# A change to a kernel

A Trainium2 kernel in Tile. Each change is traced through the code before it is run; then its result is given, and at the end why.

## The inputs

From the reference program:

~~~python
kernel_name = 'mk_adaln_ffn_d1_seqx_r2_178a76'
~~~

The reference program's inputs, by name, type and shape:

~~~text
x: float32 [2, 2048, 512]
cond_1024: float32 [2, 512]
L0_cond_weight: float32 [512, 512]
L0_ffn_gate_w: float32 [2, 512]
L0_ffn_w1: float32 [2, 512, 2048]
L0_ffn_b1: float32 [2, 2048]
L0_ffn_w2: float32 [2, 2048, 512]
L0_ffn_b2: float32 [2, 512]
L0_ffn_sw1: float32 [512, 2048]
L0_ffn_sb1: float32 [2048]
L0_ffn_sw2: float32 [2048, 512]
L0_ffn_sb2: float32 [512]
~~~

## The kernel

This version passes the check below. Parts that the changes do not touch are left out, as marked.

~~~python
import math
from contextlib import ExitStack
import concourse.bass as bass
import concourse.tile as tile
from concourse import mybir
from concourse.bass import ts
from concourse._compat import with_exitstack
F32 = mybir.dt.float32
I32 = mybir.dt.int32
AF = mybir.ActivationFunctionType
ALU = mybir.AluOpType
@with_exitstack
# ... lines 13 to 27 left out
):
    nc = tc.nc
    P = 128
    D, N = xT.shape
# ... lines 32 to 35 left out
    KD = D // P
    K2 = KD // 2
    T = 512
# ... lines 39 to 45 left out
    U = 2 * T
    NU = N // U
    NLARGE = NU - 1
    MID = NLARGE * U
# ... lines 50 to 59 left out
    box = {}
    const = ctx.enter_context(tc.tile_pool(name="const", bufs=1))
    wpool = ctx.enter_context(tc.tile_pool(name="wpool", bufs=3))
    work = ctx.enter_context(tc.tile_pool(name="work", bufs=1))
    dram = ctx.enter_context(tc.tile_pool(name="dram", bufs=1, space=bass.MemoryType.DRAM))
    psum = ctx.enter_context(tc.tile_pool(name="psum", bufs=4, space=bass.MemoryType.PSUM))
    def bank(tag, name):
        return psum.tile([P, T], F32, tag=tag, name=name)
    def io(name, shape=None):
        return work.tile(shape or [P, D], F32, tag="io", name=name, bufs=4)
    zs_all = work.tile([P, 7, K2, T], F32, tag="zs", name="zs_all")
    B11, T1, T2, T4, B21, B22, B12 = range(7)
    def zslot(i, W=T):
        return zs_all[:, i].rearrange("p k w -> p (k w)")[:, : K2 * W].rearrange("p (k w) -> p k w", k=K2)
    zD = dram.tile([N + P, D], F32, name="zD")
    zTD = [dram.tile([P, KD, U], F32, name=f"zTD{u}") for u in range(NU)]
# ... lines 76 to 80 left out
    LV = ("A11", "A12", "A22", "S1", "S2", "S3", "S4")
# ... lines 82 to 88 left out
    cw_sb = wpool.tile([P, KD, D], F32, tag="w2", name="cw_sb")
# ... lines 90 to 92 left out
    def load_xT(u, queue=nc.sync):
        xt[u] = work.tile([P, KD, U], F32, tag=f"h{u % 2}", name=f"xt{u}")
# ... lines 95 to 98 left out
    xt[0] = work.tile([P, KD, U], F32, tag="h0", name="xt0")
# ... lines 100 to 117 left out
    for _ in range(9):
# ... lines 119 to 125 left out
    before = const.tile([P, P], F32, name="before")
# ... lines 127 to 142 left out
    def sums(o, a11, a12, a21, a22):
# ... lines 144 to 152 left out
    cws = work.tile([P, B, KD, D], F32, tag="O", name="cws")
# ... lines 154 to 159 left out
    def sums0(b, tile):
        sums([tile[:, i] for i in range(4)], *halves(cws[:, b]))
        return tile
    modulate(0, (slice(0, half),))
    cwS = {0: wpool.tile([P, 4, K2, K2 * P], F32, tag="w2", name="cwS0")}
    cw2 = wpool.tile([P, KD, D], F32, tag="w2", name="cw2")
    dd = const.tile([P, KD, B], F32, name="dd")
    bsum = const.tile([P, KD], F32, name="bsum")
    def modulation_parts():
# ... lines 169 to 174 left out
        vr = work.tile([P, D], F32, tag="zrow", name="vr", bufs=2)
# ... lines 176 to 194 left out
    gdiff = work.tile([P, D], F32, tag="zrow", name="gdiff", bufs=2)
    def split_twice(todo):
        steps, held = [], {}
        def job(i, load, q, keep_sums, keep, keep_parts, then):
            def group(x, y):
                sums([y[:, : x(0, 0).shape[1], n] for n in range(4)],
# ... lines 201 to 203 left out
                    held[i] = wpool.tile([P, 4, D], F32, tag="w2", name="jobr")
                    load(held[i])
                return held[i]
            def first():
# ... lines 208 to 210 left out
                S = held["S"] = [
                    work.tile([P, 2, 2, D // 2], F32, tag="cs", name=f"jobs{l}", bufs=2) for l in range(2)
                ]
                a, b = slice(0, D // 2), slice(D // 2, D)
                sums([S[l // 2][:, l % 2] for l in range(4)],
# ... lines 216 to 219 left out
            def of_sums(l):
                S = held["S"][l]
                if l == 0:
                    y = work.tile([P, 2, 4, P], F32, tag="zp", name="y0")
                else:
                    y = work.tile([P, 2, 4, P], F32, tag="cr", name="y1", bufs=2)
                group(lambda k, m: S[:, :, k, ts(m, P)], y)
                keep(3 + 2 * l, 2, y)
            def of_blocks(l0):
                r = held[i]
                if l0 == 0:
                    y = work.tile([P, 2, 4, P], F32, tag="cr", name="yb", bufs=2)
                else:
                    y = work.tile([P, 1, 4, P], F32, tag="zrow", name="yc", bufs=2)
                rj = r.rearrange("p (j k) d -> p j k d", k=2)
                if l0 == 0:
                    part = lambda k, m, to=D // 2: rj[:, :, k, m * P : to]
                    n = 2
                else:
                    part = lambda k, m, to=D: rj[:, 1:2, k, D // 2 + m * P : to]
# ... lines 240 to 243 left out
            steps.append((4, first))
            steps.append((2.5, lambda: of_blocks(0)))
            steps.append((1.5, lambda: of_blocks(2)))
            if then:
                steps.append((4, lambda: then(q, held[i])))
            steps.append((2.5, lambda: of_sums(0)))
            steps.append((2.5, lambda: of_sums(1)))
        loads = []
        for i, j in enumerate(todo):
            job(i, *j)
        return loads[0], steps
    def job_w1(e, q):
# ... lines 256 to 263 left out
        def keep_parts(l0, n, x):
            to = w1E[e, q, :, l0 : l0 + n]
            nc.sync.dma_start(to[:, :, 0], x(0, 0)[:, :, :P])
            nc.sync.dma_start(to[:, :, 5:7].rearrange("p l m h -> p l (m h)"), x(1, 0))
# ... lines 268 to 279 left out
    def zeros_add(e, q, r):
        if q == 0:
            part[e] = work.tile([P, D], F32, tag="zrow", name=f"part{e}", bufs=2)
# ... lines 283 to 302 left out
    def split_hooks(n, wait):
        begin_first, steps = split_twice([split_jobs.pop(0) for _ in range(n)])
        total = sum(c for c, _ in steps)
        slots = 2 * (H2 - 1) - 2
        state = [0, 0.0]
        def step():
            for f in zero_late[:]:
                zero_late.remove(f)
# ... lines 311 to 315 left out
            while steps and state[1] + steps[0][0] / 2 <= upto:
                cost, f = steps.pop(0)
                state[1] += cost
                f()
        hooks = {c: [step] for c in range(H2 - 1)}
        hooks.update({("in", c): [step] for c in range(H2 - 1)})
        return hooks
# ... lines 323 to 325 left out
    def rows_of(u, j, tag="pa"):
        pt = bank(tag, f"pt{u}_{j}")
        for k in range(KD):
            nc.tensor.transpose(pt[:, ts(k, P)], zt[u][:, k, ts(j, P)], ident)
        zr = io(f"zr{u}_{j}")
        nc.scalar.copy(zr, pt)
        junk = work.tile([P, D], F32, tag="zp", name=f"junk{u}_{j}")
        c = u * (U // P) + j
        nc.vector.scalar_tensor_tensor(
            junk, zr, 1.0, gdiff, ALU.mult, ALU.mult, accum_out=score[:, c : c + 1],
        )
        nc.gpsimd.dma_start(zD[ts(c, P), :], zr)
    def z_sums(W=T, now=True):
        z = [zslot(i, W) for i in range(7)]
        steps = [
# ... lines 341 to 343 left out
        if now:
            for f in steps:
                f()
        return steps
    def quarter_sums(t, x):
        Q = x.shape[2] // 2
# ... lines 350 to 355 left out
        for slot, k, t in ((B11, 0, 0), (B21, K2, 0), (B22, K2, T), (B12, 0, T))[which]:
            nc.gpsimd.dma_start(zslot(slot), zTD[u][:, k : k + K2, t : t + T])
    lo, hi, t0, t1 = slice(0, K2), slice(K2, KD), slice(0, T), slice(T, U)
    def z_unit(u):
        b = u * U // (N // B)
        x_ = xt[u]
        z_ = zt[u] = work.tile([P, KD, U], F32, tag=f"h{2 + u % 2}", name=f"zt{u}")
# ... lines 363 to 366 left out
        x1, x2, x4 = (
            work.tile([P, K2, T], F32, tag=tag, name=f"x{i}_{u}", bufs=2)
            for i, tag in ((1, "cr"), (2, "cr"), (4, "cs"))
        )
        def product(tag, j, a, x, ps=None):
            start = ps is None
            if rows:
                rows_of(u - 1, rows.pop(0), "po" if j in (6, 7, 4, 3) else "pa")
# ... lines 375 to 383 left out
        def temps(tag):
            return [work.tile([P, T], F32, tag=tag, name=f"z{tag}{u}_{i}", bufs=2) for i in range(K2)]
# ... lines 386 to 388 left out
        p1 = product("po", 1, a11, x11)
        for i in range(K2):
            nc.scalar.copy(c1[i], p1[i])
# ... lines 392 to 394 left out
        if u == 0:
            modulate(0, (slice(half, D),))
            nc.vector.tensor_add(s1, a21, a22)
            sub_(x1, x12, x11)
            sub_(s2, s1, a11)
            sub_(s3, a11, a21)
            sub_(x2, x22, x1)
            sub_(x12, x22, x12)
            sub_(s4, a12, s2)
            sub_(x4, x21, x2)
        else:
            sub_(x1, x12, x11)
            sub_(x2, x22, x1)
            sub_(x12, x22, x12)
            sub_(x4, x21, x2)
        product("po", 2, a12, x21, p1)
        def rest1():
            for i in range(K2):
                scaled(z_[:, i, t0], p1[i], i)
        def rest5(p5):
            for i in range(K2):
                nc.vector.tensor_add(z_[:, K2 + i, t1], p5[i], u3[i])
                scaled(z_[:, K2 + i, t1], z_[:, K2 + i, t1], K2 + i)
        if u == 0:
            p5 = product("po", 5, s1, x1)
            next(modulation)
        p6 = product("pa", 6, s2, x2)
        for i in range(K2):
            nc.vector.tensor_add(u2[i], p6[i], c1[i])
# ... lines 424 to 426 left out
        p7 = product("pa", 7, s3, x12)
        for i in range(K2):
            nc.vector.tensor_add(u3[i], p7[i], u2[i])
        if u == 0:
            next(modulation)
        if u == NU - 1:
            z_sums()
            first[0][1]()
        if u > 0:
            p5 = product("po", 5, s1, x1)
        rest5(p5)
        if u == 0:
            modulate(1)
        if u == NU - 1:
            first[1][1]()
        if u == 1:
            cwS[1] = sums0(1, wpool.tile([P, 4, K2, K2 * P], F32, tag="w2", name="cwS1"))
        p4 = product("pa", 4, a22, x4)
        for i in range(K2):
            nc.vector.tensor_add(z_[:, K2 + i, t0], p4[i], u3[i])
            scaled(z_[:, K2 + i, t0], z_[:, K2 + i, t0], K2 + i)
        nc.gpsimd.dma_start(zTD[u][:, :, t0], z_[:, :, t0])
        product("po", 3, s4, x22, p5)
        for i in range(K2):
            nc.vector.tensor_add(z_[:, i, t1], p5[i], u2[i])
            scaled(z_[:, i, t1], z_[:, i, t1], i)
        nc.gpsimd.dma_start(zTD[u][:, :, t1], z_[:, :, t1])
        for j in rows:
            rows_of(u - 1, j)
# ... lines 456 to 462 left out
    def pair_blocks(wa, wb):
        at = {
            "A11": (wa, 0), "S1": (wa, 2), "S2": (wa, 4), "S3": (wa, 6),
            "A12": (wb, 0), "A22": (wb, 2), "S4": (wb, 4),
        }
        return {l: w[:, i : i + K2] for l, (w, i) in at.items()}
    def made_of(a1, keep=None):
        def made(c):
            wa, wb = pair_tiles(f"m_{c}")
            a21 = work.tile([P, K2, P], F32, tag="hs", name=f"a21_{c}", bufs=2)
# ... lines 473 to 477 left out
            def make():
                sums([w[l] for l in LV[3:]], w["A11"], w["A12"], a21, w["A22"])
                if keep is not None:
                    to = keep(c)
                    nc.gpsimd.dma_start(to[:, 2:8], wa[:, 2:8])
                    nc.gpsimd.dma_start(to[:, 12:14], wb[:, 4:6])
# ... lines 484 to 487 left out
    for c in range(H2):
        for at, k, half_ in ((0, 0, 0), (8, K2, 0), (10, K2, H2)):
            copies.append((s1W[c, :, at : at + 2], shared_a1(c + half_)[:, k : k + K2, :]))
# ... lines 491 to 497 left out
    first = []
    for u in range(NU):
        if u == NU - 1:
            first += [made(c) for c in range(2)]
        z_unit(u)
        if u + 2 < NU:
# ... lines 504 to 515 left out
    def sort_parts():
# ... lines 517 to 566 left out
        box["tab"] = tab_i
        yield
        def step(acc, r, at, by, name):
            jump = small(name, [P, NB])
            nc.vector.tensor_scalar(jump, r, at, by, ALU.is_ge, ALU.mult)
            nc.vector.tensor_add(acc, acc, jump)
        def line(name, of, by, plus):
            v = small(name)
            nc.vector.tensor_scalar(v, of, by, plus, ALU.mult, add)
# ... lines 576 to 581 left out
        by = line("by0", ua, -1.0, float(MID + T))
        nc.vector.tensor_sub(by, by, tb)
        step(pos0, r0, ua, by, "j0")
        at = small("at1")
        nc.vector.tensor_add(at, ua, tb)
        step(pos0, r0, at, line("by1", pc2, -1.0, 2.0 * P), "j1")
# ... lines 588 to 590 left out
        at = line("at2", ua, -1.0, float(MID))
        step(pos, r1, at, tb, "j2")
        at3 = line("at3", at, 1.0, float(T))
# ... lines 594 to 624 left out
        box["idx"] = idx
# ... lines 626 to 632 left out
    def run_late(n, ahead=2):
        begin_late(n)
        for _ in range(min(n, len(late))):
            late.pop(0)[0]()
        begin_late(ahead)
    def unit(name, W, src, bias, row, hooks, after):
        V = 2 * W
        def half_bank(tag, name):
            return bank(tag, name)[:, :W]
        weights, a2, d2, first_ws, split, split1 = src
        h11, h22, h12 = (
            work.tile([P, H2, W], F32, tag=f"h{i}", name=f"h{i}{name}") for i in (0, 1, 3)
        )
        h21 = None
        def end_before(part):
            nonlocal h21
            for f in box.get("tail", ((), ()))[part]:
# ... lines 650 to 652 left out
            h21 = work.tile([P, H2, W], F32, tag="h2", name=f"h2{name}")
        Q = W // 2
        def quarter(x):
            return x.rearrange("p k w -> p (k w)").rearrange("p (c q) -> p c q", q=Q)
        places = [quarter(zslot(i, W)) for i in range(7)]
        class Operand:
            def __init__(self, x, at):
                left, right = slice(0, Q), slice(Q, W)
                b11, b12, b21, b22 = x[:, :H4, left], x[:, :H4, right], x[:, H4:, left], x[:, H4:, right]
                t1, t2, t4 = (places[i] for i in at[:3])
                t3 = places[at[3]] if len(at) > 3 else b12
                self.of = {"a11": b11, "S1": t1, "S2": t2, "S3": t3, "a22": t4, "a12": b21, "S4": b22}
                self.sums = [
                    lambda: nc.vector.tensor_sub(t1, b12, b11),
                    lambda: nc.vector.tensor_sub(t2, b22, t1),
                    lambda: nc.vector.tensor_sub(t3, b22, b12),
                    lambda: nc.vector.tensor_sub(t4, b21, t2),
                ]
        if split is not None:
            x1 = Operand(h11, (0, 1, 3, 2))
        def layer1_once():
            ws = list(first_ws) + [weights(c) for c in range(len(first_ws), 2)]
            class Pair:
                def __init__(self, c):
                    self.c, self.w = c, ws[c][0]
                    self.s1, self.u2, self.u3 = (
                        work.tile([P, W], F32, tag=tag, name=f"{tag}{name}_{c}", bufs=2)
                        for tag in ("s1", "u2", "u3")
                    )
                    self.b1 = half_bank("pa", f"p1{name}_{c}")
                def product(self, ps, l, zi, start=False):
                    for k in range(K2):
                        nc.tensor.matmul(
                            ps, self.w[l][:, k, :], zslot(zi, W)[:, k, :],
# ... lines 687 to 691 left out
                def p1(self):
                    self.product(self.b1, "A11", B11, True)
# ... lines 694 to 696 left out
                def p2(self):
                    self.product(self.b1, "A12", B21)
                    self.relu(h11[:, self.c, :], self.b1, 0)
                def p5(self):
                    self.b5 = half_bank("po", f"p5{name}_{self.c}")
                    self.product(self.b5, "S1", T1, True)
                def p6(self):
                    self.product(self.b1, "S2", T2)
                    nc.scalar.copy(self.u2, self.b1)
                def p7(self):
                    self.product(self.b1, "S3", B12)
                    nc.scalar.copy(self.u3, self.b1)
                def c22(self):
                    nc.vector.tensor_add(h22[:, self.c, :], self.b5, self.u3)
                def p4(self):
                    self.product(self.b1, "A22", T4)
                    self.relu(h21[:, self.c, :], self.b1, 1)
                def end(self):
                    self.relu(h12[:, self.c, :], h12[:, self.c, :], 0)
                    self.relu(h22[:, self.c, :], h22[:, self.c, :], 1)
                def p3(self):
                    self.product(self.b5, "S4", B22)
                    nc.vector.tensor_add(h12[:, self.c, :], self.b5, self.u2)
            before, ended = None, []
            for c in range(H2):
                if c == 0:
                    ws[0][1]()
                if c + 1 < H2:
                    ws[c + 1][1]()
                pair = Pair(c)
                pair.p1()
                if c == 0:
                    end_before(0)
                if c < H2 - 1:
                    pair.p5()
# ... lines 732 to 737 stand in the diff
                    before.p2()
                    for f in hooks.get(("in", c), ()):
                        f()
                    pair.p6()
                    before.p3()
                    pair.p7()
                    pair.p5()
                    pair.c22()
                else:
                    pair.p6()
                    if c == 0:
                        end_before(1)
                    for f in hooks.get(("in", c), ()):
                        f()
                    if before:
                        before.p3()
                        before.p2()
                    pair.p7()
                    pair.c22()
                if len(ws) < min(c + 3, H2):
# ... lines 758 to 760 left out
                if c > 1:
                    ended.pop(0)()
                for f in hooks.get(c, ()):
                    f()
                ended.append(pair.end)
                before = pair
            before.p4()
            if split is not None:
                for f in x1.sums:
                    f()
            before.p3()
            for f in ended:
                f()
        def layer1_twice():
            def plan(j):
                return [
                    ("A11", B11, h11, None), ("S2", T2, h12, h11), ("S3", B12, h21, h12), ("S1", T1, h22, None),
                    ("A12", B21, h11, h11), ("A22", T4, h21, h21), ("S4", B22, h12, h12),
                ][j]
            steps = [(j, g) for j in range(7) for g in range(2)]
            ws = list(first_ws)
            wb_later = []
            def load(n):
                j, g = steps[n]
# ... lines 785 to 794 left out
            class Operand1:
                def __init__(self, j, t=None):
                    x = zslot(plan(j)[1], W)
                    b11, b12, b21, b22 = x[:, 0, :Q], x[:, 0, Q:], x[:, 1, :Q], x[:, 1, Q:]
                    if t is None:
                        t = work.tile([P, 4, Q], F32, tag="cr", name=f"t{name}_{j}", bufs=2)
                        quarter_sums(t, x)
                    t1, t2, t3, t4 = (t[:, i] for i in range(4))
                    self.of = {"a11": b11, "S1": t1, "S2": t2, "S3": t3, "a22": t4, "a12": b21, "S4": b22}
            plus = nc.vector.tensor_add
            adds, relus, later = [], [], []
            class Step:
                def __init__(self, n, x):
                    self.n, self.x = n, x
                    j, self.g = self.j, _ = steps[n]
                    self.w = ws[n]
                    self.o = quarters(plan(j)[2], self.g)
                    self.base = None if plan(j)[3] is None else quarters(plan(j)[3], self.g)
                    self.s1, self.u2, self.u3 = (
                        work.tile([P, W], F32, tag=tag, name=f"{tag}{name}_{n}", bufs=2)
# ... lines 815 to 817 left out
                def product(self, ps, m, start=False):
                    k = PARTS.index(m)
                    w = self.w[k // 4]
                    for i in range(2):
                        nc.tensor.matmul(
                            halves_of(ps)[:, i], w[:, i, k % 4], self.x.of[m],
# ... lines 824 to 830 left out
                        plus(self.o[i], halves_of(b), halves_of(u))
                def p1(self):
                    self.product(self.b1, "a11", True)
                    nc.scalar.copy(self.s1, self.b1)
                def p2(self):
                    self.product(self.b1, "a12")
                    if self.base:
                        plus(self.o[0], halves_of(self.b1), self.base[0])
                    else:
                        nc.scalar.copy(self.o[0], halves_of(self.b1))
                def p5(self):
                    self.b5 = bank("po", f"S1{name}_{self.n}")
                    self.product(self.b5, "S1", True)
                def p6(self):
                    self.product(self.b1, "S2")
                    nc.scalar.copy(self.u2, self.b1)
                def p7(self):
                    self.product(self.b1, "S3")
                    nc.scalar.copy(self.u3, self.b1)
                    self.out2(3, self.b5, self.u3)
# ... lines 851 to 857 stand in the diff
                        nc.scalar.copy(self.o[2], halves_of(self.b1))
                    nc.scalar.copy(self.b1, self.s1)
                def p3(self):
                    self.product(self.b5, "S4")
                    self.out2(1, self.b5, self.u2)
                def end(self):
                    g = self.g
                    relus.extend(later)
                    later.clear()
                    done = {3: (h22, 1), 4: (h11, 0), 5: (h21, 1), 6: (h12, 0)}.get(self.j)
                    if self.j == 3:
                        for o, x in ((h12, h22), (h22, h21)):
                            for m in range(2):
                                at = slice(m * H4 + 2 * g, m * H4 + 2 * g + 2)
                                adds.append(lambda o=o[:, at], x=x[:, at]: plus(o, o, x))
                    if done:
                        now = [] if self.j == 4 else later
                        h, half = done
                        for c in (2 * g, 2 * g + 1, H4 + 2 * g, H4 + 2 * g + 1):
                            now.append(lambda c=c: nc.scalar.activation(
                                h[:, c, :], h[:, c, :], AF.Relu,
                                bias=bias[:, c + half * H2 : c + half * H2 + 1], scale=1.0,
                            ))
                        if self.j == 4:
                            relus[:0] = now
            beside = [hooks.get(k, ()) for c in range(H2) for k in (("in", c), c)]
            state = [0, 0]
            def more():
                state[0] += 1
                upto = min(len(beside), len(beside) * state[0] // (2 * len(steps) - 2))
# ... lines 888 to 891 left out
            def give(todo, n):
                for _ in range(min(n, len(todo))):
                    todo.pop(0)()
            first_sums = z_sums(W, False)
            x = Operand1(0, box.pop("t"))
            before = None
            for n, (j, g) in enumerate(steps):
                if 2 < n + 2 < len(steps):
                    load(n + 2)
                step = Step(n, x)
                step.p1()
                if n == 0:
                    end_before(0)
                step.p5()
                if before:
                    before.p4()
                step.p6()
                if n == 0:
                    end_before(1)
                give(relus, 2)
                give(adds, 2)
                more()
                if n == 0:
                    give(first_sums, 2)
                if n == len(steps) - 1:
                    before.p3()
                    step.p7()
                    before.p2()
                else:
                    if before:
                        before.p3()
                        before.p2()
                    step.p7()
                give(wb_later, 1)
                give(relus, 2 if n < len(steps) - 1 else 0)
                give(adds, 2)
                if n == 0:
                    give(first_sums, 2)
                else:
                    run_late(1)
                if g == 1:
                    x = x_next
                elif j < 6:
                    x_next = Operand1(j + 1)
                if before:
                    before.end()
                if n >= len(steps) - 3:
# ... lines 939 to 950 stand in the diff
            layer1_once()
        run_late(len(late))
        o_t = work.tile([P, KD, V], F32, tag="O", name=f"o{name}")
        lo, hi, t0, t1 = slice(0, K2), slice(K2, KD), slice(0, W), slice(W, V)
        o11, o12, o21, o22 = o_t[:, lo, t0], o_t[:, lo, t1], o_t[:, hi, t0], o_t[:, hi, t1]
        def at(name):
            for f in hooks.get(name, ()):
                f()
        left, right = slice(0, D // 2), slice(D // 2, D)
        def layer2_once():
            def product(tag, j, wsrc, h, ps=None):
                w = wpool.tile([P, H2, D // 2], F32, tag="w2", name=f"w2{name}_{j}")
                for k, part in enumerate(wsrc):
                    n = H2 // len(wsrc)
                    nc.sync.dma_start(w[:, k * n : (k + 1) * n], part)
                start = ps is None
                if start:
                    ps = [half_bank(tag, f"q{j}{name}_{i}") for i in range(K2)]
                for c in range(H2):
                    for i in range(K2):
# ... lines 971 to 975 left out
            def block_sums(o, x0, x1):
                for c in range(0, H2, 2):
                    nc.vector.tensor_sub(o[:, c : c + 2, :], x0[:, c : c + 2, :], x1[:, c : c + 2, :])
# ... lines 979 to 987 left out
            at("m0")
            block_sums(h11, h12, h11)
            q3 = product("pa", 3, d2(3), h22)
            for i in range(K2):
                nc.scalar.copy(o12[:, i], q3[i])
            product("po", 2, [a2(1)[:, :, left]], h21, q1)
            for i in range(K2):
                nc.scalar.activation(o11[:, i], q1[i], AF.Identity, bias=row[:, i : i + 1], scale=1.0)
            block_sums(h12, h22, h12)
            at("m1")
            block_sums(h22, h22, h11)
            q7 = product("pa", 7, d2(2), h12)
            block_sums(h21, h21, h22)
            q6 = product("po", 6, d2(1), h22)
            at("m2")
            tt(o21, q6, o22)
            nc.vector.tensor_add(o12, o12, o21)
            tt(o21, q7, o21)
            q5 = product("po", 5, d2(0), h11)
            at("m3")
            stt(o22, q5, row[:, K2:], o21)
            stt(o12, q5, row[:, :K2], o12)
            q4 = product("pa", 4, [a2(1)[:, :, right]], h21)
            at("m4")
            stt(o21, q4, row[:, K2:], o21)
        def parts(l):
            if l[0] == "S":
                k0, k1 = d2(int(l[1]) - 1)
            else:
                blocks = a2(int(l[2]) - 1)[:, :, right if l == "A22" else left]
                k0, k1 = blocks[:, :H4, :], blocks[:, H4:, :]
            return k0[:, :, :P], k1, split(LV.index(l))
        def layer2_twice():
            c1, c2 = (work.tile([P, K2, W], F32, tag="cr", name=f"c{i}{name}", bufs=2) for i in range(2))
            places.append(quarter(c1))
            def difference(o, x0, x1):
                return [
# ... lines 1025 to 1031 stand in the diff
                if b is None:
                    return [lambda: nc.vector.tensor_add(o, o, x)]
                return [
                    lambda i=i: nc.vector.scalar_tensor_tensor(
                        o[:, i], o[:, i], b[:, i : i + 1], x[:, i], add, add
                    )
                    for i in range(K2)
                ]
            def seven_weights(step, l):
                a11, both, sums_of = parts(l)
                w = {}
                t = wpool.tile([P, H4, 4, P], F32, tag="w2", name=f"w2{name}_{step}_0")
                nc.sync.dma_start(t[:, :, 0], a11)
                nc.sync.dma_start(t[:, :, 1:], sums_of[:, :, :3])
                w.update({m: t[:, :, i] for i, m in enumerate(("a11", "S1", "S2", "S3"))})
                t = wpool.tile([P, 3 * H4 * P], F32, tag="w2", name=f"w2{name}_{step}_1")
                u = t[:, : 2 * H4 * P].rearrange("p (c d) -> p c d", d=2 * P)
                nc.sync.dma_start(u, both)
                w["a12"], w["a22"] = u[:, :, :P], u[:, :, P:]
                w["S4"] = t[:, 2 * H4 * P :].rearrange("p (c d) -> p c d", d=P)
                nc.sync.dma_start(w["S4"], sums_of[:, :, 3])
                return w
            class Seven:
                def __init__(self, step, l, x, o):
                    self.step, self.x = step, x
                    self.w = asked.pop(step)
                    self.o11, self.o12, self.o21, self.o22 = (
# ... lines 1059 to 1061 left out
                    self.s1, self.u2 = (
                        work.tile([P, Q], F32, tag=tag, name=f"{tag}{name}_{step}", bufs=2) for tag in ("s1", "u2")
                    )
                    self.u3 = work.tile([P, Q], F32, tag="u3q", name=f"u3{name}_{step}")
                    self.b1 = bank("pa", f"a11{name}_{step}")[:, :Q]
                def product(self, ps, m, start=False):
                    for c in range(H4):
                        nc.tensor.matmul(
                            ps, self.w[m][:, c, :], self.x.of[m][:, c, :],
# ... lines 1071 to 1080 left out
                def p1(self):
                    self.product(self.b1, "a11", True)
                    nc.scalar.copy(self.s1, self.b1)
                def p5(self):
                    self.b5 = bank("po", f"S1{name}_{self.step}")[:, :Q]
                    self.product(self.b5, "S1", True)
                def p6(self):
                    self.next_sum("S2", self.u2, self.s1)
                def p7(self):
                    self.next_sum("S3", self.u3, self.u2)
                def c22(self):
                    nc.vector.tensor_add(self.o22, self.b5, self.u3)
                def p4(self):
                    self.next_sum("a22", self.o21, self.u3)
                    if self.chain:
                        nc.scalar.copy(self.b1, self.s1)
                def p3(self):
                    self.product(self.b5, "S4")
                    nc.vector.tensor_add(self.o12, self.b5, self.u2)
                def p2(self):
                    self.product(self.b1, "a12")
                    nc.scalar.copy(self.o11, self.b1)
            before, asked = None, {1: seven_weights(1, "A11")}
            following = {1: (3, "S4"), 3: (2, "A12"), 2: (5, "S1"), 5: (7, "S3"), 7: (6, "S2"), 6: (4, "A22")}
# ... lines 1105 to 1111 stand in the diff
                else:
# ... lines 1113 to 1122 stand in the diff
                    done = max(done, upto)
                    if n == 4 and step in following:
                        asked[following[step][0]] = seven_weights(*following[step])
                    at(("n", step, n))
# ... lines 1127 to 1133 stand in the diff
            at("m2")
            seven(7, "S3", x7, c1, difference(h21, h21, h22) + x6.sums)
            seven(6, "S2", x6, c2, x4.sums + plus(o12, o22) + plus(o11, o21, rlo) + plus(o22, c1))
            at("m3")
            seven(4, "A22", x4, c2, plus(o21, c2) + plus(o12, o21, rlo)
                  + plus(o22, o21, rhi) + plus(o21, c1), 5)
            at("m4")
            box["tail"] = [before.p3], [before.p2, *plus(o21, c2, rhi)]
        if split is None:
            layer2_once()
        else:
            layer2_twice()
        def put(j):
            then = after(j)
            def rest():
                pt = bank("pa", f"po{name}_{j}")
                for k in range(KD):
                    nc.tensor.transpose(pt[:, ts(k, P)], o_t[:, k, ts(j, P)], ident)
                then(pt)
            return rest
# ... lines 1154 to 1156 left out
    def piece(name, zt, n, load, bias, hooks, after):
# ... lines 1158 to 1168 left out
        for g in range(NG):
            wa, wb = load(g)
            h = work.tile([P, GC, T], F32, tag=f"h{g % 2}", name=f"h{name}_{g}")
# ... lines 1172 to 1184 left out
            if prev is not None:
                layer2(*prev)
            prev = (wb, h, g)
            for f in hooks.get(g, ()):
                f()
        late.append(lambda: lambda: layer2(*prev, [after(j) for j in range(n // P)]))
    def hosted(name, zt, load, bias, after):
        W = 2 * P
        po = []
        ws = [load(0, W)]
        def step(c):
            w = ws[c]
            if c + 1 < H2:
                ws.append(load(c + 1, W))
            if c == 0:
                po.append(bank("po", f"po{name}"))
            h = work.tile([P, 2, P], F32, tag="hs", name=f"h{name}_{c}", bufs=2)
            ph = bank("pa", f"ph{name}_{c}")
            for i in range(2):
                for k in range(KD):
                    nc.tensor.matmul(
                        ph[:, ts(i, P)], w[:, k * W + i * P : k * W + (i + 1) * P], zt[:, k, :],
# ... lines 1207 to 1213 left out
            def second():
                for i in range(2):
                    at = KD * W + i * D
                    nc.tensor.matmul(
                        po[0], h[:, i, :], w[:, at : at + D],
# ... lines 1219 to 1222 left out
            box[name] = second
        hooks = {("in", c): [lambda c=c: step(c)] for c in range(H2)}
        hooks.update({c: [lambda: box.pop(name)()] for c in range(H2)})
        return hooks
# ... lines 1227 to 1256 left out
    def begin(k):
        ev = nc.values_load(
            box["tab"][:, k : k + 1], engines=(mybir.EngineType.SP,), min_val=0, max_val=E - 1,
            skip_runtime_bounds_check_because="a comparison's result, 0 or 1",
        )
        b1p = work.tile([P, HC], F32, tag="b1p", name=f"b1p{k}", bufs=3)
        nc.sync.dma_start(b1p, b1T[bass.ds(ev, 1), :, :].rearrange("e p c -> p (e c)"))
        if pieces[k][1] >= T:
            zero = work.tile([P, KD], F32, tag="zc", name=f"zc{k}", bufs=2)
            nc.sync.dma_start(zero, zeroR[bass.ds(ev, 1), :].rearrange("e (k p) -> p (e k)", p=P))
        else:
            zero = work.tile([P, D], F32, tag="zrow", name=f"zrow{k}", bufs=2)
            nc.sync.dma_start(zero, zeroR[bass.ds(ev, 1), :].to_broadcast([P, D]))
        return ev, b1p, zero
    def gather(r, c):
        nc.gpsimd.indirect_dma_start(
            out=r, out_offset=None, in_=zD[:, :],
            in_offset=bass.IndirectOffsetOnAxis(ap=box["idx"][:, c : c + 1], axis=0),
        )
    def turn(name, rows, to, which=None):
        for q in range(KD) if which is None else which:
# ... lines 1278 to 1280 left out
            nc.scalar.copy(to(q), pt[:, : len(rows) * P])
    def prepare_unit(k):
        s0, n = pieces[k]
        W = n // 2
        slots = {(0, 0): B11, (1, 0): B21, (1, 1): B22, (0, 1): B12}
        def m0():
            rows = []
            for i in range(2):
                t = work.tile([P, 2, D], F32, tag="cs", name=f"rows{k}_{i}", bufs=2)
                rows += [t[:, 0], t[:, 1]]
            rows += [work.tile([P, D], F32, tag="u3", name=f"row{k}_{i}", bufs=2) for i in range(2)]
# ... lines 1292 to 1295 left out
            box["rows"] = rows
        def half(t, which):
            rows = box["rows"][t * (W // P) : (t + 1) * (W // P)]
            turn(f"{k}_{t}", rows, lambda q: zslot(slots[q // K2, t], W)[:, q % K2, :], which)
        def first_sums():
            if n < U:
                box["z"] = z_sums(W, False)
                box["z"].pop(0)()
            else:
                box["t"] = work.tile([P, 4, W // 2], F32, tag="cs", name=f"t{k}", bufs=2)
                quarter_sums(box["t"], zslot(B11, W))
        return {
            "m0": [m0, lambda: box.update(b=begin(k))],
# ... lines 1309 to 1313 left out
            ("n", 4, 8): [lambda: [f() for f in box.pop("z", ())]],
        }
    def prepare_rows(k, key, tile_of, at0, at1):
        s0, n = pieces[k]
        def first():
# ... lines 1319 to 1322 left out
            box[key] = zt, rows, begin(k)
        def second():
            zt, rows, _ = box[key]
            per = T // n
            for q0 in range(0, KD, per):
                pt = bank("pa", f"pst{k}_{q0}")
                for q in range(q0, q0 + per):
                    for j, r in enumerate(rows):
                        at = (q - q0) * n + j * P
                        nc.tensor.transpose(pt[:, at : at + P], r[:, ts(q, P)], ident)
                nc.scalar.copy(zt[:, q0 : q0 + per, :n], pt.rearrange("p (q n) -> p q n", n=n))
        return {at0: [first], at1: [second]}
    def zp_tile():
        return work.tile([P, KD, 2 * P], F32, tag="zp", name="zp")
# ... lines 1337 to 1342 left out
    def routed_after(k, zero=None):
        def after(j):
            c = pieces[k][0] // P + j
            at = bass.IndirectOffsetOnAxis(ap=box["idx"][:, c : c + 1], axis=0)
            ar = io(f"ar{c}")
            nc.gpsimd.indirect_dma_start(out=ar, out_offset=None, in_=accD[:, :], in_offset=at)
            if zero is not None:
                nc.vector.tensor_add(ar, ar, zero)
            def then(pt):
                nc.vector.tensor_add(ar, pt, ar)
                nc.gpsimd.indirect_dma_start(out=out[:, :], out_offset=at, in_=ar, in_offset=None)
            return then
        return after
    LARGE, HALF, SMALLS = NLARGE, NLARGE + 1, NLARGE + 2
# ... lines 1357 to 1371 left out
    def first_weights(get, which=((0,), (1,), (2,)), make=False):
        def do():
            weights = get()
            box["ws"] = []
            for c in which:
# ... lines 1377 to 1379 left out
                box["ws"].append(w[:2])
        def first_make():
            w, make = box["ws"][0]
            make()
            box["ws"][0] = w, lambda: None
        return {("n", 6, 5): [do], ("n", 4, 4): [first_make]} if make else {("n", 6, 5): [do]}
    def next_routed(k):
        which = [(LV.index(l), g) for l, g in (("A11", 0), ("A11", 1), ("S2", 0))]
        return merge(prepare_unit(k), first_weights(
            lambda: routed_weights(k, box["b"][0]), which if k < NLARGE else ((0,), (1,)), k == NLARGE
        ))
    def next_small(k, at0=("n", 3, 1), at1=("n", 4, 8)):
        return prepare_rows(k, "zp", zp_tile, at0, at1)
    box["ws"] = [(w, lambda: None) for w, _ in first]
    for u in range(NU):
        hooks = split_hooks(5, 2 if u == 0 else 1)
        if u == 0:
            hooks = merge(hooks, {c: [sort_step] for c in [*range(1, H2 - 1), "m2"]})
        elif u < 3:
            hooks = merge(hooks, {k: [sort_step] for c in range(H2) for k in (("in", c), c)})
        if u == 2:
# ... lines 1401 to 1408 stand in the diff
            hooks = merge(hooks, {
                ("n", 6, 7): [lambda: load_z(u + 1, slice(0, 3))],
                ("n", 4, 2): [lambda: load_z(u + 1, slice(3, 4))],
                ("n", 4, 7): [lambda: box.update(z=z_sums(now=False)), lambda: box["z"].pop(0)()],
                ("n", 4, 8): [lambda: box["z"].pop(0)()] * 3,
            })
# ... lines 1415 to 1423 stand in the diff
        else:
            hooks = merge(hooks, next_routed(0), next_small(SMALLS))
        unit(f"s{u}", T, shared_src(u, box["ws"]), b1_sb[:, E, :], bsum, hooks, shared_after(u))
    def hosted_small(k):
        zp, _, (ev, b1s, zrow) = box["zp"]
        own = one_of(ev)
        def load(c, W):
            w = wpool.tile([P, KD * W + 2 * D], F32, tag="w2", name=f"ws{k}_{c}")
            nc.sync.dma_start(
                w[:, : KD * W].rearrange("p (k h) -> p k h", k=KD),
                w1[own, :, ts(c, W)].rearrange("e (k p) h -> p (e k) h", p=P),
            )
            nc.sync.dma_start(
                w[:, KD * W :].rearrange("p (c d) -> p c d", c=2),
                w2[own, ts(c, W), :].rearrange("e (c p) d -> p (e c) d", p=P),
            )
            return w
        return hosted(f"r{k}", zp[:, :, :P], load, b1s, routed_after(k, zrow))
    for k in range(NLARGE + 1):
        ev, b1p, zcol = box["b"]
        one = one_of(ev)
        src = (
# ... lines 1446 to 1450 left out
            box["ws"],
# ... lines 1452 to 1454 left out
        if k < NLARGE:
            hooks = merge(hosted_small(SMALLS + k), next_routed(k + 1))
        else:
            hooks = next_small(HALF, "m1", "m3")
        if k + 1 < NLARGE:
            hooks = merge(hooks, next_small(SMALLS + k + 1))
        unit(f"r{k}", pieces[k][1] // 2, src, b1p, zcol, hooks, routed_after(k))
    s0, n = pieces[HALF]
    zt, _, (ev, b1p, zrow) = box["zp"]
    one = one_of(ev)
    def load(g):
        at = 2 * (g % 3)
        a = zs_all[:, at : at + 2].rearrange("p s k w -> p (s k w)").rearrange("p (k h) -> p k h", k=KD)
        nc.sync.dma_start(a, w1[one, :, ts(g, GC * P)].rearrange("e (k p) h -> p (e k) h", p=P))
        c = wpool.tile([P, GC, D], F32, tag="w2", name=f"w2l_{g}")
        nc.sync.dma_start(c, w2[one, ts(g, GC * P), :].rearrange("e (c p) d -> p (e c) d", p=P))
        return a, c
    piece("l", zt, n, load, b1p, {}, routed_after(HALF, zrow))
    run_late(len(late))
def kernel(x, cond_1024, L0_cond_weight, L0_ffn_gate_w, L0_ffn_w1, L0_ffn_b1,
# ... lines 1475 to 1479 left out
    B, S, D = a["x"].shape
    P = 128
    KD = D // P
# ... lines 1483 to 1512 left out
~~~

## The check

Each version is built for the chip and then run in the instruction-level simulator with its race detector on. The run must end, and the outputs must be finite and agree with the reference within bounds. A version can fail by a data race, a semaphore race, a deadlock, NaN or inf, wrong values, a read of memory that it has not written, or a refusal by the build. The simulator fills memory that was never written with NaN and refuses most reads of bytes that still belong to an earlier tile. Tile gives a tile its slot at its first write; tiles of one tag take their slots in the order in which the code first writes them, while other ready work may be reordered; a deadlock over slots is found when the kernel is built.

## Change 1, to the kernel above

~~~diff
--- before.py
+++ after.py
@@ -732,6 +732,8 @@
                 if before:
                     before.p4()
                     before.p1_again()
+                for f in hooks.get(("at", c), ()):
+                    f()
                 if c == H2 - 1:
                     pair.p2()
                     pair.p1_again()
@@ -851,7 +853,8 @@
                 def p4(self):
                     self.product(self.b1, "a22")
                     if self.base:
-                        t = work.tile([P, W], F32, tag="cs", name=f"c{name}_{self.n}", bufs=2)
+                        tag = "cs" if self.n < len(steps) - 1 else "zrow"
+                        t = work.tile([P, W], F32, tag=tag, name=f"c{name}_{self.n}", bufs=2)
                         nc.scalar.copy(t, self.b1)
                         plus(self.o[2], halves_of(t), self.base[2])
                     else:
@@ -939,12 +942,15 @@
                     give(x1.sums, {1: 2}.get(len(steps) - n, 1))
                 more()
                 before = step
-            before.p4()
-            before.p3()
-            before.p2()
-            give(x1.sums, 1)
-            before.end()
-            give(relus + later, 16)
+            def ended():
+                todo = relus + later
+                relus.clear()
+                later.clear()
+                return todo
+            def end_last():
+                before.end()
+                return ended()
+            box["first layer"] = before, ended(), end_last
         if split1:
             layer1_twice()
         else:
@@ -1025,7 +1031,7 @@
                     lambda c=c: nc.vector.tensor_sub(o[:, c : c + 2, :], x0[:, c : c + 2, :], x1[:, c : c + 2, :])
                     for c in range(0, H2, 2)
                 ]
-            x3, x2 = Operand(h22, (4, 5, 6, 7)), Operand(h21, (0, 1, 2, 3))
+            x3, x2 = Operand(h22, (4, 6, 5, 7)), Operand(h21, (0, 1, 2, 3))
             x5, x7 = Operand(h11, (4, 5, 6, 7)), Operand(h12, (1, 2, 3))
             x6, x4 = Operand(h22, (4, 5, 6)), Operand(h21, (1, 2, 3))
             def plus(o, x, b=None):
@@ -1105,7 +1111,11 @@
             def seven(step, l, x, o, fill, from_=1):
                 nonlocal before
                 this = Seven(step, l, x, o)
-                if before is None:
+                relus = []
+                if before is None and "first layer" in box:
+                    last, relus, end_last = box.pop("first layer")
+                    order = [this.p1, last.p4, this.p5, last.p3, this.p6, last.p2, this.p7]
+                elif before is None:
                     order = [this.p1, this.p5, this.p6, this.p7]
                 elif step == 4:
                     order = [this.p1, before.p4, this.p6, before.p3, before.p2, this.p7, this.p5, this.p4]
@@ -1113,10 +1123,19 @@
                     order = [this.p1, before.p4, before.p3, before.p2, this.p6, this.p5, this.p7]
                 fill, done = list(fill), 0
                 slots = min(7, len(order)) - from_ + 1
+                both = [this.p5, this.p7]
                 for n, f in enumerate(order, 1):
                     f()
-                    if n == (7 if before else 4):
-                        this.c22()
+                    if f in both:
+                        both.remove(f)
+                        if not both:
+                            this.c22()
+                    if relus is not None and before is None and n > 1:
+                        if len(order) == 7 and n == 6:
+                            relus += end_last()
+                        for g in relus[:4]:
+                            g()
+                        del relus[:4]
                     upto = -(-len(fill) * max(0, n - from_ + 1) // slots)
                     for g in fill[done:upto]:
                         g()
@@ -1127,7 +1146,7 @@
                 before = this
             at("m0")
             rlo, rhi = row[:, :K2], row[:, K2:]
-            seven(1, "A11", x1, o21, x3.sums)
+            seven(1, "A11", x1, o21, x3.sums, 4 if "first layer" in box else 1)
             seven(3, "S4", x3, o12, x2.sums + difference(h11, h12, h11))
             seven(2, "A12", x2, o11, x5.sums + difference(h12, h22, h12), 2)
             seven(5, "S1", x5, o22, difference(h22, h22, h11) + x7.sums)
@@ -1401,8 +1420,9 @@
             hooks = merge(hooks, {"m2": [sort_step]})
         if u == 0:
             hooks = merge(hooks, {
-                ("in", 0): [lambda: [rows_of(NU - 1, j) for j in range(3)]],
-                0: [lambda: [rows_of(NU - 1, j) for j in range(3, 6)]],
+                ("at", 0): [lambda: [rows_of(NU - 1, j) for j in range(2)]],
+                ("in", 0): [lambda: [rows_of(NU - 1, j) for j in range(2, 4)]],
+                0: [lambda: [rows_of(NU - 1, j) for j in range(4, 6)]],
                 ("in", 1): [lambda: [rows_of(NU - 1, j) for j in range(6, U // P)]],
             })
         if u < NU - 1:
@@ -1415,9 +1435,10 @@
         if u < 2:
             todo = (copies[: 3 * H2], copies[3 * H2 :])[u]
             n = 5 if u == 0 else 3
+            engine = nc.sync if u == 0 else nc.gpsimd
             for i, step in enumerate((1, 3, 2, 5, 7, 6)):
                 hooks = merge(hooks, {("n", step, 4): [
-                    lambda to=to, of=of: nc.sync.dma_start(to, of) for to, of in todo[i * n : (i + 1) * n]
+                    lambda to=to, of=of, engine=engine: engine.dma_start(to, of) for to, of in todo[i * n : (i + 1) * n]
                 ]})
         if u + 1 < NU:
             hooks = merge(hooks, first_weights(lambda: shared_weights(u + 1)))
~~~

### Trace

1. The diff, in order.
 - `layer1_once` gains hooks under key `("at", c)`.
 - `Step.p4` puts `t` of the last step (n = 13) under tag "zrow" instead of "cs"; both have bufs=2.
 - The end of `layer1_twice` no longer runs `p4`, `p3`, `p2`, `end` and the relus. It stores them in `box["first layer"]`.
 - `x3` takes places (4, 6, 5, 7) instead of (4, 5, 6, 7).
 - `seven` interleaves the stored work, with a new `c22` rule and a `from_` of 4.
 - `rows_of(NU - 1, j)` is spread 2/2/2/2, touching tags pa, io and zp.
 - The copies of u = 1 go through GpSimd.

2. Who consumes `box["first layer"]`? `next_routed` passes the `which` list of `(LV.index(l), g)` pairs for k < NLARGE only. Shared units and k = NLARGE take `((0,), ...)`, the `layer1_once` form. The predicate lines of the routed `src` are left out. The printed hooks for k < NLARGE use `("n", step, n)` keys, which only `layer2_twice` fires, so the stored entry is popped in the same unit. `run_late` in between handles other work.

3. Order in `seven(1)`: p1, last.p4, p5, last.p3, p6, last.p2, p7. `last.p4` reads `b1`, then copies `s1` back into `b1`; `last.p2` accumulates there later. The sequence p4, p3, p2 is the one removed. `this.b1` and `this.b5` are other banks of pa and po (bufs=4 each), so groups do not share a bank.

4. The relu backlog. Steps 10 and 11 produce h21 relus, steps 12 and 13 h12 relus. In iteration 13 four wait; `give(relus, 2)` leaves 2. The `end` of step 12 adds 4 for h21 and leaves 4 for h12 in `later`. `ended()` thus returns 10. They run 4 at n=2, 4 at n=3, 2 at n=4. At n=6, after last.p2, `end_last()` adds the last 4 and they run at once. The old total, 14, was within `give(..., 16)`. None is dropped, and none for h12 g=1 precedes its p4, p3 or p2. The first readers of h21 and h12 are the fills of `seven(3)`, later.

5. The removed `give(x1.sums, 1)`: iterations 11, 12 and 13 give 1 + 1 + 2 = 4, all of `x1.sums`. The list is already empty, so nothing is lost.

6. Is a place overwritten while step 13 still reads it? Step 13 (j=6) uses `zslot(B22)` = place 5: a12 and S4 are views of it, and a22 is in the "cr" tile. Fill of `seven(1)`: 4 sums, slots = 7 - 4 + 1 = 4, so one each at n = 4, 5, 6, 7. The sums go t1 to place 4, t2 to 6, t3 to 7, t4 to 5. Place 5 is written at n=7, after last.p3 (n=4) and last.p2 (n=6). This is exactly why 5 and 6 were exchanged.

7. Does the exchange hurt the next user? `x5.sums` writes place 4, then 5, in `seven(2, ..., 2)`: 8 fills over 6 slots, two after n=2. At n=2 `before.p4` has read x3's a22 at place 5. p3 and p2 read h22 directly. S1, S2 and S3 of x3 were read in `seven(3)`. All are program-ordered reads before writes, and Tile adds the waits.

8. `c22`: `both` holds p5 and p7 and fires after the second. With `last`: n=7. Plain first: n=4. Default: n=7. Step 4 (p7 at 6, p5 at 7): n=7. The same places as before. Bound-method equality needs the same object, so last's methods do not match.

9. Slots. "cr": t_5 is dead after step 11, t_6 until last.p4. `c1` is first written at n=6 and takes t_5's slot. "u3": step 13 wrote and read its u3 in p7 within the loop, so the gather rows of "m0" can get both slots. "s1"/"u2": Seven 1 takes step 12's slots, whose reads ended in iteration 13; Seven 3 takes step 13's after the deferred reads.

10. "cs": the "m0" hook writes two "cs" row tiles that live long. A deferred `t` in "cs" would wait on them; the new tag "zrow" avoids that. In "zrow" the live tile is the hosted small piece's `zero`, read by `tensor_add(ar, ar, zero)` before layer 2. The next zrow is asked for at `("n", 3, 1)`. `t` fits the second slot: 512 × 4 = 2 KiB, equal to [P, D]. No cycle.

11. "w2", bufs=3: `seven_weights(1)` asks for two tiles while step 13 still holds its weights. The tile choice in `load` is left out. Could this.p1 wait on last.p2? p1, p5, p6 and p7 of Seven 1 read a11, S1, S2, S3, all in the first tile. Only the second tile (a12, a22, S4) might wait for last.p2, and it is first read in `seven(3)`. Weights for step 3, asked at n=4, may wait for last.p2 too; PE does not need them before. No printed line forms a cycle.

12. `("at", 0)`: rows 0 and 1 run after `pair.p5()`, the rest at ("in",0), 0 and ("in",1). zt[NU-1] shares a tag with an h tile (h3 if NU is even, h2 otherwise). h12 and h21 are first written by p3 and p4 of pair 0. p3 comes in trip c=1, after the ("in",1) hooks. In that trip p4 comes before them, but only if NU were odd would it clash; U // P = 8 rows were split with rows 6 and 7 at ("in",1) already, and that point is unmoved. `sort_step` begins at hook 1, after all scores. pa needs one bank per row and io four slots, freed by the DMA out. junk and y0 share zp in program order.

13. Copies on GpSimd: plain F32 DRAM to DRAM, with no transpose. The Trainium skill's DMA page allows plain transfers there. Data values are bound as defaults in each lambda. Later readers of the DRAM tiles get a wait from Tile whichever queue writes. The printed copies, which are those of u = 0 on `nc.sync`, are 2 × 128 runs of 512 B each, modest.

14. Weighing: no fault was found. The riskiest new access is the x3 sum written to place 5 beside the deferred reads of B22; it is closed by `from_` = 4 and order (4, 6, 5, 7), which put it after last.p2. What remains is slot holding in w2, where `load` is not printed. The forecast is a pass.

Verdict before the run: it passes the check (chance of passing: 85 in 100).

### Result

The version passed the check. It also gave the right result on a Trainium2 chip.

## Why change 1 passed

A near version deadlocked:

~~~text
DeadlockException: Deadlock detected!
Tile w2r0_3_1_5740 (needed by I-5741, InstDMACopy from kernel.py::1054) is waiting for a slot of tag 'w2' of pool 'wpool' (bufs=3); all of that tag's slots are held by w2r0_1_0_5657, w2r0_1_1_5660, w2r0_3_0_5737.
Tile cr0_13_5712 (needed by I-5713, InstTensorCopy from kernel.py::857) is waiting for a slot of tag 'cs' of pool 'work' (bufs=2); all of that tag's slots are held by rows1_0_5663, rows1_1_5664.
Tile ar1_6179 (needed by I-6182, InstDMACopy from kernel.py::1366) is waiting for a slot of tag 'io' of pool 'work' (bufs=4); all of that tag's slots are held by ar0_6175, zr1_0_5667, zr1_1_5668, zr6_0_5776.
[cut]
~~~

From that version to this one:

~~~diff
--- before.py
+++ after.py
@@ -854,5 +854,6 @@
                     self.product(self.b1, "a22")
                     if self.base:
-                        t = work.tile([P, W], F32, tag="cs", name=f"c{name}_{self.n}", bufs=2)
+                        tag = "cs" if self.n < len(steps) - 1 else "zrow"
+                        t = work.tile([P, W], F32, tag=tag, name=f"c{name}_{self.n}", bufs=2)
                         nc.scalar.copy(t, self.b1)
                         plus(self.o[2], halves_of(t), self.base[2])
@@ -1031,5 +1032,5 @@
                     for c in range(0, H2, 2)
                 ]
-            x3, x2 = Operand(h22, (4, 5, 6, 7)), Operand(h21, (0, 1, 2, 3))
+            x3, x2 = Operand(h22, (4, 6, 5, 7)), Operand(h21, (0, 1, 2, 3))
             x5, x7 = Operand(h11, (4, 5, 6, 7)), Operand(h12, (1, 2, 3))
             x6, x4 = Operand(h22, (4, 5, 6)), Operand(h21, (1, 2, 3))
@@ -1146,5 +1147,5 @@
             at("m0")
             rlo, rhi = row[:, :K2], row[:, K2:]
-            seven(1, "A11", x1, o21, x3.sums)
+            seven(1, "A11", x1, o21, x3.sums, 4 if "first layer" in box else 1)
             seven(3, "S4", x3, o12, x2.sums + difference(h11, h12, h11))
             seven(2, "A12", x2, o11, x5.sums + difference(h12, h22, h12), 2)
@@ -1435,7 +1436,8 @@
             todo = (copies[: 3 * H2], copies[3 * H2 :])[u]
             n = 5 if u == 0 else 3
+            engine = nc.sync if u == 0 else nc.gpsimd
             for i, step in enumerate((1, 3, 2, 5, 7, 6)):
                 hooks = merge(hooks, {("n", step, 4): [
-                    lambda to=to, of=of: nc.sync.dma_start(to, of) for to, of in todo[i * n : (i + 1) * n]
+                    lambda to=to, of=of, engine=engine: engine.dma_start(to, of) for to, of in todo[i * n : (i + 1) * n]
                 ]})
         if u + 1 < NU:
~~~

The most fragile place is the deferred last step of `layer1_twice`. Its `last.p4` now runs inside `seven(1)`, after `at("m0")` has asked for two "cs" tiles (bufs=2) for the gathered rows. The near version still put `t` under "cs". Its message names the pair: `cr0_13_5712` waits for a slot held by `rows1_0_5663` and `rows1_1_5664`. The rows are read only by later transposes, likely behind `last.p2` on the in-order TensorE stream. `last.p2` needs `self.b1`, which `p4` refills only after copying it to `t`. The "w2" and "io" entries are likely consequences. That tiles of one tag take slots in code order comes from the checker's rule.

`tag = "cs" if self.n < len(steps) - 1 else "zrow"` takes only the last step out of that queue.

A second place is `zslot(B22)`, place 5, which `last.p3` (n=4) and `last.p2` (n=6) read. By the code, the near order (4, 5, 6, 7) with `from_` = 1 writes place 5 at n=2, so both would read new sums; its values were not run. With (4, 6, 5, 7) and `from_` = 4, place 5 is written at n=7. `from_` = 4 alone would write it at n=5, before last.p2. The exchange alone would write it at n=6, in the fill that follows last.p2, so for place 5 the exchange is the edit that is needed.

The trace in hindsight. The forecast was right. Step 10 decided it: it says a deferred `t` in "cs" would wait on the row tiles, which is the near version's message. Step 6 closed the place 5 overwrite with a correct count.



The pass settles the doubts of step 11 about "w2" and of step 10 about "zrow". Step 2 rested on the unprinted `src` predicate, step 10 on where `hosted` calls `after`, step 11 on the unprinted `load`, and step 13 on the unprinted declarations behind `copies`. The chip run separately shows that the passing version gives right results there.

To carry over. When the tail of one phase is moved behind hooks that prefetch for the next, check each tile the tail still has to write against tags those hooks fill, and each scratch place it still has to read against the sums now issued before it.
